# A change to a kernel

A Trainium2 kernel in raw Bass. Each change is traced through the code before it is run; then its result is given, and at the end why.

## The inputs

The reference program's inputs, by name, type and shape:

~~~text
dense_ctx: float32 [512, 16]
ids: int32 [512, 50]
tbl_0: float32 [1250, 300]
tbl_1: float32 [12500, 300]
tbl_2: float32 [1250, 300]
tbl_3: float32 [1250, 300]
tbl_4: float32 [1000, 300]
tbl_5: float32 [1000, 300]
tbl_6: float32 [1250, 300]
tbl_7: float32 [12500, 300]
tbl_8: float32 [12500, 300]
tbl_9: float32 [1250, 300]
tbl_10: float32 [1000, 300]
tbl_11: float32 [1250, 300]
tbl_12: float32 [12500, 300]
tbl_13: float32 [1000, 300]
tbl_14: float32 [1250, 300]
tbl_15: float32 [1250, 300]
tbl_16: float32 [1250, 300]
tbl_17: float32 [1250, 300]
tbl_18: float32 [1250, 300]
tbl_19: float32 [12500, 300]
tbl_20: float32 [1000, 300]
tbl_21: float32 [1000, 300]
tbl_22: float32 [1250, 300]
tbl_23: float32 [1250, 300]
tbl_24: float32 [1000, 300]
tbl_25: float32 [1000, 300]
tbl_26: float32 [1250, 300]
tbl_27: float32 [12500, 300]
tbl_28: float32 [1250, 300]
tbl_29: float32 [1000, 300]
tbl_30: float32 [1000, 300]
tbl_31: float32 [1000, 300]
tbl_32: float32 [1000, 300]
tbl_33: float32 [1000, 300]
tbl_34: float32 [1250, 300]
tbl_35: float32 [1000, 300]
tbl_36: float32 [1000, 300]
tbl_37: float32 [1250, 300]
tbl_38: float32 [1000, 300]
tbl_39: float32 [1250, 300]
tbl_40: float32 [1000, 300]
tbl_41: float32 [1000, 300]
tbl_42: float32 [1000, 300]
tbl_43: float32 [1250, 300]
tbl_44: float32 [1250, 300]
tbl_45: float32 [1250, 300]
tbl_46: float32 [1000, 300]
tbl_47: float32 [1000, 300]
tbl_48: float32 [1000, 300]
tbl_49: float32 [1000, 300]
r_label_embedding: float32 [512, 200, 300]
W_top1: float32 [216, 512]
b_top1: float32 [512]
W_top2: float32 [512, 256]
b_top2: float32 [256]
W_top3: float32 [256, 1]
L0_rec_w1: float32 [300, 8]
L0_rec_b1: float32 [8]
L0_rec_w2: float32 [8, 1]
L0_rec_w3: float32 [300, 8]
L0_rec_b3: float32 [8]
L0_rec_w4: float32 [8, 1]
L0_rec_w5: float32 [600, 300]
L0_rec_b5: float32 [300]
L0_rec_w6: float32 [300, 300]
L0_rec_b6: float32 [300]
L0_rec_w7: float32 [44850, 300]
L0_rec_b7: float32 [300]
L0_rec_w8: float32 [600, 300]
L0_rec_b8: float32 [300]
L0_rec_v: float32 [300, 4]
~~~

## The kernel

This version passes the check below. Parts that the changes do not touch are left out, as marked.

~~~python
from contextlib import ExitStack
import numpy as np
import concourse.bass as bass
from concourse import mybir
F32 = mybir.dt.float32
I32 = mybir.dt.int32
ALU = mybir.AluOpType
ACT = mybir.ActivationFunctionType
AX = mybir.AxisListType
P = 128
B, F, E, K = 512, 50, 300, 200
T = 8
C = 4
BT = B // P
EC, ECH = 3, E // 3
# ... lines 16 to 19 left out
DG = 5
ROUNDS = E // 2 // DG
LEFT, PERIOD = 2 * P, 45
WINDOWS = [(s, DG * (r + 1) + P * s) for r in range(ROUNDS) for s in range(2)]
WINDOWS += [(2, LEFT + DG * (m + 1)) for m in range(PERIOD // DG)]
# ... lines 25 to 27 left out
LAST = [[(0, 140), (0, 145), (0, 150), (1, 91), (1, 103)], [(0, 140), (0, 145), (0, 150), (1, 115), (1, 127)]]
LAST_ROW = [LEFT, LEFT + RUN]
WN = len(WINDOWS)
UNITS_OF_W7 = WN + len(LAST)
HD = 464
assert LEFT + 2 * RUN - 1 + E // 2 < HD and ROUNDS * DG * 2 == E
def tiles_of(u):
    return DG if u < WN else len(LAST[u - WN])
def rows_of(u, k):
    return P if u < WN else (RUN * DG, RIM * ARC)[LAST[u - WN][k][0]]
JOIN, ALONE = 40, 44
def alone(t):
    return [(WN + n, t, t + 1) for n in range(len(LAST))]
VISITS = ([(u, 0, 1) for u in range(JOIN)] + [(u, 0, 2) for u in range(JOIN, WN)] + alone(0)
          + [(u, 1, 3) for u in range(JOIN)] + alone(1)
          + [(u, 2, 3) for u in range(JOIN, ALONE)] + [(u, 2, 4) for u in range(ALONE, WN)] + alone(2)
# ... lines 44 to 46 left out
SR = 3
TILES = [(v, t) for v, (_, lo, hi) in enumerate(VISITS) for t in range(lo, hi)]
ENDS = np.cumsum([hi - lo for _, lo, hi in VISITS]).tolist()
BEGUN = np.concatenate([[0], np.cumsum([tiles_of(VISITS[v][0]) for v, _ in TILES])])
DONE = [max(x for x, (_, n) in enumerate(TILES) if n == t) for t in range(BT)]
FILLS, FILL_OF = [], {}
for v, visit in enumerate(VISITS):
    u = visit[0]
    if u % 2 and u < WN and VISITS[v - 1] == (u - 1,) + visit[1:]:
# ... lines 56 to 59 left out
def fill_parts(f):
    return 1 if VISITS[FILLS[f][0]][0] < WN else 2
def fill_count(f):
    return 16 * sum(fill_parts(n) for n in range(f % SR, f + 1, SR))
def later(x, n):
    return int(np.searchsorted(BEGUN, BEGUN[min(x, len(TILES))] + n))
def place(m):
    return int(np.searchsorted(BEGUN, m, "right")) - 1
GB = 64
FP = F // 2
GN = 5
NB = FP // GN
GROUPS = B // GB
SLOTS = 60
# ... lines 74 to 79 stand in the diff
CHUNKS = BT * LC
SBUFS, TBUFS = 8, 11
MORE = 56
BIG = (1, 7, 8, 12, 19, 27)
ORDER = BIG + tuple(f for f in range(F) if f not in BIG)
def pair_order():
    p = np.arange(P)
    row = np.zeros((2, UNITS_OF_W7, DG, P), int)
    for u in range(UNITS_OF_W7):
        for k in range(tiles_of(u)):
            if u < WN:
                s, begin = WINDOWS[u]
                row[0, u, k] = k + (P * s + p if s < 2 else LEFT + p % PERIOD)
                row[1, u, k] = begin + p
            else:
                kind, step = LAST[u - WN][k]
                if kind == 0:
                    n = LAST_ROW[u - WN] + p // DG
                    row[0, u, k], row[1, u, k] = n + p % DG, n + step
                else:
                    n = EDGE + p // ARC
                    row[0, u, k], row[1, u, k] = n, n + step + p % ARC
    i, j = row % E
    there, seen = np.zeros(i.shape, bool), np.zeros((E, E), bool)
    for u in range(UNITS_OF_W7):
        for k in range(tiles_of(u)):
            for n in range(rows_of(u, k)):
                lo, hi = sorted((i[u, k, n], j[u, k, n]))
                there[u, k, n] = lo < hi and not seen[lo, hi]
                seen[lo, hi] = True
    assert there.sum() == PAIRS
    return i, j, there
def label_slot(c):
    if c < MORE:
        return c % SBUFS, c // SBUFS + 1
    n, turn = (c - MORE) % TBUFS, (c - MORE) // TBUFS + 1
    return n, turn + (MORE // SBUFS if n < SBUFS else 0)
def chunk_before(c):
    mine = label_slot(c)[0]
    earlier = [n for n in range(c) if label_slot(n)[0] == mine]
# ... lines 120 to 124 left out
AHEAD = 2
VECTOR, TENSOR, SCALAR = {}, {}, {}
def place_attention():
    def vector(x, *step):
        VECTOR.setdefault(x, []).append(step)
    def tensor(x, *step):
        TENSOR.setdefault(x, []).append(step)
# ... lines 132 to 136 left out
    def weighed(x, j, b):
        vector(x, "weights", j, b)
        tensor(later(x, 4), "sum", j, b)
    def divided(x, j):
        vector(x, "rden", j, 0)
        scalar(x, "q", j, 0)
        tensor(later(x, 8), "transpose", j, 0)
        scalar(later(x, 8), "qT", j, 0)
# ... lines 145 to 154 stand in the diff
            end = place(m - 1)
            scalar(end, "abs", j, b)
            if b == NB - 1:
                scalar(end, "exp", j, 0)
            if j == AHEAD:
# ... lines 160 to 165 stand in the diff
                weighed(place(half), j - 1, 2 * b - 3)
                weighed(end, j - 1, 2 * b - 2)
            if b == 4:
                divided(end, j - 1)
# ... lines 170 to 178 stand in the diff
    u, lo, hi = VISITS[v]
# ... lines 180 to 196 stand in the diff
place_labels()
LABEL_X = {c: x for x, c in LABELS_AT.items()}
CHAIN, TOWER = {}, {}
for t in range(BT - 1):
    CHAIN[later(DONE[t], 4)] = (t, 0)
    CHAIN[later(DONE[t], 9)] = (t, 1)
for t in range(BT):
    for half, steps in enumerate(((0, 1), (2, 3, 4, 5))):
        c = LC * t + LC // 2 * (half + 1) - 1
        if c in LABEL_X:
            for n, step in enumerate(steps):
                x = later(LABEL_X[c], 24 + 12 * n)
                if t == 0:
                    x = max(x, later(DONE[1], 60 + 24 * half + 12 * n))
                if x < len(TILES):
                    TOWER[x] = (t, step)
def build(nc, a, out):
    with ExitStack() as ctx:
# ... lines 215 to 218 left out
        def sem(name):
            return ctx.enter_context(nc.semaphore(name))
        def chunks(ap):
            return ap.rearrange("p (c b) -> p c b", b=P)
        stream = sb("stream", [P, SLOTS, EW])
        sflat = stream[:, :, :].rearrange("p n e -> p (n e)")
        raw = sb("raw", [P, RAWS, DG * E])
        rflat = raw[:, :, :].rearrange("p s n -> p (s n)")
        first = sb("first", [P, BT, KINDS * DG, P])
        flat0, flat1 = (first[:, 2 * n:2 * n + 2, :, :].rearrange("p t k n -> p (t k n)") for n in range(2))
        second = sb("second", [P, SR, 2, 2 * P])
        cross = sb("cross", [P, CR, DG, P])
# ... lines 231 to 236 stand in the diff
        at = 2 * P + 2 * (E + 1)
        w6T = flat0[0:ECH, at:at + EC * E].rearrange("p (c e) -> p c e", c=EC)
        b6 = flat0[0:ECH, at + EC * E:at + EC * E + EC]
        at = UNITS_OF_W7 * DG * C
        vi, vj = (flat1[:, n * at:(n + 1) * at].rearrange("p (n c) -> p n c", c=C) for n in range(2))
        wt1 = flat0[0:KZ, 0:2 * H1].rearrange("p (c n) -> p c n", c=2)
        wt2 = flat0[:, 2 * H1:2 * H1 + 4 * H2].rearrange("p (c n) -> p c n", c=4)
        at = 2 * H1 + 4 * H2
        wt1c, ctxT = flat0[0:CTX, at:at + H1], flat0[0:CTX, at + H1:at + H1 + B]
        w8 = sb("w8", [ECH, 2 * EC, E])
        hT = sb("hT", [ECH, EC, B])
        g = sb("g", [P, UNITS_OF_W7 * DG])
        ident = sb("ident", [P, P])
        mask = sb("mask", [P, GB])
        b5 = sb("b5", [ECH, EC])
        brow = sb("brow", [1, 2, E])
        ones = sb("ones", [1, P])
        side = sb("side", [P, 1])
# ... lines 255 to 260 stand in the diff
        ids = sb("ids", [P, GROUPS * FP], I32)
        idx = sb("idx", [P, GROUPS * FP], I32)
        absum = room[:, 2 * E + 12 * FP:2 * E + 14 * FP].rearrange("p (a n) -> p a n", a=2)
        padrow = room[:, 2 * E + 14 * FP:2 * E + 15 * FP]
        padded = sb("padded", [P, FP], I32)
# ... lines 266 to 270 left out
        qT = sb("qT", [ECH, EC, 2, P])
# ... lines 272 to 274 left out
        f7T = qT[:, 1:, :, :].rearrange("p c s b -> p (c s b)")[:, 0:EC * P].rearrange("p (c b) -> p c b", c=EC)
# ... lines 276 to 281 left out
        acc = pb("acc", [P, BT, 512])
        xp = pb("xp", [P, 4, 512])
        o8p = xp[:, 3, 0:E]
        ajunk = o8p
        s_ids = sem("ids_loaded")
        s_pre = sem("score_weights_loaded")
        s_v = sem("v_loaded")
        s_wa = sem("early_weights_loaded")
        s_top = sem("top_weights_loaded")
# ... lines 291 to 296 stand in the diff
        s_last = sem("last_second_factors_loaded")
        s_sc = sem("w7_scaled")
        s_lab = [sem(f"labels_loaded_{n}") for n in range(TBUFS)]
        s_out = sem("out_written")
# ... lines 301 to 311 left out
        s_ms = sem("mask_steps")
        s_mx = sem("max_ready")
        s_pr = sem("softmax_exp_ready")
        s_shr = sem("shrink_ready")
# ... lines 316 to 321 stand in the diff
        s_qT = sem("qT_ready")
        s_hx = sem("h_product")
        s_h = sem("hT_ready")
        s_fo = sem("folded_weights_summed")
        s_fe = sem("folded_weights_ready")
        s_cr = sem("cross_ready")
# ... lines 328 to 344 left out
        h_rows = nc.dram_tensor("h_rows", (HD, B), F32, kind="Internal").ap()
        engines = ctx.enter_context(nc.Block())
        def labels(c):
            n = label_slot(c)[0]
            n, size = HOMES[n] if n < SBUFS else n, LK * E
            if n < 6:
                return sflat[:, n * LK * EW:n * LK * EW + size]
            if n == 6:
                return early[:, 0:size]
            if n == 7:
                return spare[:, :]
# ... lines 356 to 361 stand in the diff
            return s_gat[slot(j, n)], 16 * ((FP * j + n) // SLOTS + 1)
        def fields(j, part):
            if j != HALVED:
                return 0, FP
            return (GN * FRONT, FP) if part else (0, GN * FRONT)
        def turn(j, part):
            return j + (j > HALVED or part)
# ... lines 369 to 378 stand in the diff
            sp.dma_start(w12, a["w24"]).then_inc(s_pre, 16)
            sp.dma_start(wsw, a["w13"]).then_inc(s_pre, 16)
            sp.dma_start(vi, a["vi"]).then_inc(s_v, 16)
            sp.dma_start(vj, a["vj"]).then_inc(s_v, 16)
            sp.dma_start(w5, a["w5"].rearrange("(c p) e -> p c e", p=ECH)).then_inc(s_wa, 16)
            sp.dma_start(w6T, a["w6T"].rearrange("(c p) e -> p c e", p=ECH)).then_inc(s_wa, 16)
            sp.dma_start(b6, a["b6"]).then_inc(s_wa, 16)
            sp.dma_start(b5[:, :], a["b5"]).then_inc(s_wa, 16)
            sp.dma_start(w8[:, :, :], a["w8"].rearrange("(c p) e -> p c e", p=ECH)).then_inc(s_wa, 16)
# ... lines 388 to 391 left out
                    sp.wait_ge(s_cf, ENDS[v - RAWS])
                sp.dma_start(raw[:, v % RAWS, :], a["w7"][VISITS[v][0]]).then_inc(s_raw[v % RAWS], 16)
            def second_load(f):
                v = FILLS[f][0]
# ... lines 396 to 406 stand in the diff
                        src[1:1] = [[(WINDOWS[u + 1][1] - begin) * B, 2]]
                    to = second[:, f % SR, 0:2, 0:w] if n == 2 else second[:, f % SR, 0, 0:w]
                    sp.dma_start(to, bass.AP(h_rows.tensor, begin * B + lo * P, src)).then_inc(s_se[f % SR], 16)
                else:
                    sp.dma_start(second[0:RUN * DG, f % SR, 0, 0:P],
                                 h_rows_from(LAST_ROW[u - WN], lo, (1, RUN), (1, DG))).then_inc(s_se[f % SR], 16)
                    sp.dma_start(second[0:RIM * ARC, f % SR, 1, 0:P],
                                 h_rows_from(EDGE, lo, (1, RIM), (0, ARC))).then_inc(s_se[f % SR], 16)
            for v in range(RAWS):
# ... lines 416 to 422 stand in the diff
                    .then_inc(s_fi[t][s], 16)
            def first_left(t):
                for at, count in ((0, PERIOD), (PERIOD, PERIOD), (2 * PERIOD, 36), (2 * PERIOD + 36, 2)):
                    sp.dma_start(first[at:at + count, t, 2 * DG:3 * DG, :],
                                 h_rows_from(LEFT + at % PERIOD, t, (1, count), (1, DG))).then_inc(s_fi[t][2], 16)
            def label_load(c):
                n = label_slot(c)[0]
                before = chunk_before(c)
                if before is not None:
                    sp.wait_ge(s_lu, before + 1)
# ... lines 433 to 448 stand in the diff
                if FILL_OF[v] == (filled, 0):
                    second_load(filled)
                    filled += 1
                w7_load(v)
                now, earlier = ENDS[v - RAWS], ENDS[v - RAWS - 1] if v > RAWS else 0
                for t in range(1, BT):
                    if earlier < later(H_AT[t], 5) <= now:
                        h_out(t)
                    if earlier < later(H_AT[t], 10) <= now:
                        sp.wait_ge(s_hp[t], 16)
                        sp.wait_ge(s_hw[t], 32)
                        first_plain(t, 0)
# ... lines 461 to 469 stand in the diff
                    sp.wait_ge(s_cr, DONE[1] + 1)
                    sp.dma_start(wt1, a["wt1"][0:K, :].rearrange("(c p) n -> p c n", p=KZ)).then_inc(s_top, 16)
                    sp.dma_start(wt1c, a["wt1"][K:K + CTX, :]).then_inc(s_top, 16)
# ... lines 473 to 477 left out
                while sent >= SBUFS and sent - SBUFS in LABEL_X and sent < MORE + SBUFS \
                        and later(LABEL_X[sent - SBUFS], 8) <= now:
                    label_load(sent)
                    sent += 1
            for c in range(sent, CHUNKS):
                if label_slot(c) == (SBUFS, 1):
                    sp.wait_ge(s_cf, len(TILES))
                if label_slot(c) == (TBUFS - 1, 1):
                    sp.wait_ge(s_cr, len(TILES))
                label_load(c)
            sp.wait_ge(s_out, 16 * BT)
        @engines.gpsimd
        def _(pool):
            pool.memset(ident[:, :], 0.0).then_inc(s_ident, 1)
            pool.memset(ones[:, :], 1.0).then_inc(s_ident, 1)
            pool.wait_ge(s_ident, 2)
            pool.affine_select(out=ident[:, :], in_=ident[:, :], compare_op=ALU.not_equal, fill=1.0, base=0,
                               pattern=[[-1, P]], channel_multiplier=1).then_inc(s_ident, 1)
            pool.wait_ge(s_idx, 1)
# ... lines 497 to 515 stand in the diff
                                src = h_rows_from(LAST_ROW[n] + step, t, (1, RUN), (0, DG))
# ... lines 517 to 523 stand in the diff
                t = c // LC
                pool.wait_ge(s_o8t, 2 * t + 1)
                n, turn = label_slot(c)
                pool.wait_ge(s_lab[n], 16 * turn)
                for k in range(LK - pool_rows(c), LK):
                    sl = labels(c)[:, k * E:(k + 1) * E]
                    ins = pool.tensor_tensor(sl, sl, o8[:, t % 2, :], ALU.mult)
                ins.then_inc(s_lp, 1)
        @engines.vector
        def _(dve):
# ... lines 534 to 537 left out
            dve.tensor_scalar(idx[:, :], ids[:, :], 2.0, side[:, 0:1], ALU.mult, ALU.add).then_inc(s_idx, 1)
            dve.memset(padrow[:, :], PAD)
            dve.memset(stream[:, :, E:E + 1], 1.0)
# ... lines 541 to 544 left out
            dve.tensor_tensor(mask[:, :], ident[:, 0:GB], ident[:, GB:P], ALU.add).then_inc(s_mask, 1)
            dve.wait_ge(s_v, 32)
            dve.tensor_tensor(vi, vi, vj, ALU.mult).then_inc(s_gp, 1)
            dve.wait_ge(s_gp, 1)
            dve.tensor_reduce(g[:, :], vi, AX.X, ALU.add).then_inc(s_g, 1)
            dve.wait_ge(s_wsc, 2)
            def score(j, n):
                dve.wait_ge(*gathered(j, n))
                for a2 in range(2):
                    m = 2 * (FP * j + n) + a2
                    if m >= 2:
                        dve.wait_ge(s_sco, m - 1)
                    dve.scalar_tensor_tensor(junk[:, a2, :], stream[:, slot(j, n), 0:E], 1.0, wsc[:, a2, 0:E],
                                             ALU.mult, ALU.mult, accum_out=sa[:, j % 2, a2, n:n + 1]).then_inc(s_sco, 1)
            def maximum(j, part=0):
                (lo, hi), n = fields(j, part), turn(j, part)
                dve.wait_ge(s_abs, FP * j + hi)
                dve.tensor_scalar(padded[:, lo:hi], absum[:, j % 2, lo:hi], 0.0, None, ALU.is_equal).then_inc(s_ms, 1)
                dve.wait_ge(s_ms, 6 * n + 1)
                dve.wait_ge(s_e1, n + 1)
                for s in range(2):
                    dve.copy_predicated(es[:, j % 2, s, lo:hi], padded[:, lo:hi], padrow[:, lo:hi]).then_inc(s_ms, 1)
                dve.wait_ge(s_ms, 6 * n + 3)
                dve.tensor_reduce(nm[:, :], es[:, j % 2, :, lo:hi], AX.X, ALU.max).then_inc(s_ms, 1)
                dve.wait_ge(s_ms, 6 * n + 4)
                for here, there in ((slice(0, GB), slice(GB, P)), (slice(GB, P), slice(0, GB))):
                    if lo:
                        dve.scalar_tensor_tensor(swap[here, :], nm[there, :], -1.0, nmax_front[there, :], ALU.mult,
                                                 ALU.min).then_inc(s_ms, 1)
                    else:
                        dve.tensor_scalar(swap[here, :], nm[there, :], -1.0, None, ALU.mult).then_inc(s_ms, 1)
                dve.wait_ge(s_ms, 6 * n + 6)
                if n:
                    dve.wait_ge(s_pr, n)
                to = nmax_front if hi < FP else nmax
                dve.scalar_tensor_tensor(to[:, :], nm[:, :], -1.0, swap[:, :], ALU.mult, ALU.min).then_inc(s_mx, 1)
            def shrink_front():
                dve.wait_ge(s_shr, 2)
                dve.wait_ge(s_ws, NB * HALVED + FRONT)
                dve.tensor_scalar(xp[:, HALVED % 2, 0:E + 1], xp[:, HALVED % 2, 0:E + 1], shrink[:, 0:1], None, ALU.mult)\
                    .then_inc(s_shrunk, 1)
            def weights(j, b):
                q = NB * j + b
                if b == 0 or (j, b) == (HALVED, FRONT):
                    dve.wait_ge(s_pr, turn(j, int(b > 0)) + 1)
                if q >= STS:
                    dve.wait_ge(s_ws, q - STS + 1)
                shape = [P, GN, 2, GB]
# ... lines 593 to 607 stand in the diff
                    s = WINDOWS[u][0]
                    if (t, s) not in taken:
                        taken.add((t, s))
                        dve.wait_ge(s_fi[t][s], (16, 16, 4 * 16)[s])
                    other, n = second[:, f % SR, sub, (t - lo) * P:(t - lo + 1) * P], scaled(v)
                    ins = dve.tensor_tensor(cross[:, x % CR, 0:n, :], first[:, t, DG * s:DG * s + n, :],
                                            other.unsqueeze(1).broadcast_to([P, n, P]), ALU.mult)
                    for k in range(n, DG):
                        ins = dve.scalar_tensor_tensor(cross[:, x % CR, k, :], first[:, t, DG * s + k, :],
                                                       g[:, DG * u + k:DG * u + k + 1], other, ALU.mult, ALU.mult)
                    ins.then_inc(s_cr, 1)
                    return
# ... lines 620 to 626 stand in the diff
            for n in range(FP):
                score(0, n)
            for n in range(FP):
                score(1, n)
# ... lines 631 to 634 left out
                if n == GN * FRONT:
# ... lines 636 to 642 left out
            for b in range(FRONT, NB):
# ... lines 644 to 656 left out
            def label_chunk(c):
# ... lines 658 to 660 left out
                n, turn = label_slot(c)
                dve.wait_ge(s_lab[n], 16 * turn)
                for k in range(LK - pool_rows(c)):
                    sl = labels(c)[:, k * E:(k + 1) * E]
                    at = c % LC * LK + k
                    ins = dve.tensor_tensor_reduce(sl, sl, o8p, 1.0, 0.0, ALU.mult, ALU.add, z[:, t % 2, at:at + 1])
                ins.then_inc(s_lu, 1)
            done = 0
            for x in range(len(TILES)):
                cross_tile(x)
                for step, j, b in VECTOR.get(x, ()):
                    if step == "score":
                        score(j, b)
                    elif step == "max":
# ... lines 675 to 680 stand in the diff
                    label_chunk(LABELS_AT[x])
                    done += 1
            for c in range(done, CHUNKS):
                label_chunk(c)
        @engines.scalar
        def _(act):
            def abs_sums(j, lo, hi):
                for n in range(lo, hi):
                    m = FP * j + n
# ... lines 690 to 692 left out
                    act.activation(ajunk, stream[:, slot(j, n), 0:E], ACT.Abs, accum_out=absum[:, j % 2, n:n + 1])\
                        .then_inc(s_abs, 1)
            def exponentials(j, part=0):
                lo, hi = fields(j, part)
                act.wait_ge(s_sco, 2 * (FP * j + hi))
                for s in range(2):
                    ins = act.activation(es[:, j % 2, s, lo:hi], sa[:, j % 2, s, lo:hi], ACT.Exp, bias=wsc[:, s, E:E + 1])
                ins.then_inc(s_e1, 1)
# ... lines 701 to 707 stand in the diff
                        half = slice(s * GB, (s + 1) * GB)
                        act.activation(shrink[half, :], nmax_front[half, s:s + 1], ACT.Exp, bias=nmax[half, s:s + 1],
                                       scale=-1.0).then_inc(s_shr, 1)
                to = nmax_front if hi < FP else nmax
                for s in range(2):
                    ins = act.activation(pr[:, j % 2, s, lo:hi], es[:, j % 2, s, lo:hi], ACT.Exp, bias=to[:, s:s + 1])
                ins.then_inc(s_pr, 1)
            def take_q(j):
                act.wait_ge(s_rd, j + 1)
                if j:
                    act.wait_ge(s_qx, j)
                act.activation(q_sb[:, :], xp[:, j % 2, 0:E], ACT.Copy, scale=rden[:, j % 2:j % 2 + 1]).then_inc(s_q, 1)
# ... lines 720 to 738 stand in the diff
                for k in range(scaled(v)):
                    tile = raw[0:rows_of(u, k), v % RAWS, k * E:(k + 1) * E]
                    act.activation(tile, tile, ACT.Copy, scale=g[0:rows_of(u, k), DG * u + k:DG * u + k + 1])\
                        .then_inc(s_sc, 1)
            def folded():
                act.wait_ge(s_fo, 1)
                for m in range(EC):
                    act.activation(w8[:, m, :], xp[0:ECH, m, 0:E], ACT.Copy).then_inc(s_fe, 1)
# ... lines 747 to 750 left out
            abs_sums(0, 20, FP)
# ... lines 752 to 758 left out
            abs_sums(1, 1 + 6 * LEAD, GN * FRONT)
            exponentials(1, 0)
            abs_sums(1, GN * FRONT, GN * FRONT + 2)
            softmax(1, 0)
            abs_sums(1, GN * FRONT + 2, 20)
# ... lines 764 to 766 left out
            abs_sums(1, 23, FP)
            exponentials(1, 1)
            softmax(1, 1)
            take_q(AHEAD - 1)
            take_qT(AHEAD - 1)
            take_h(AHEAD // 2 - 1)
            def chain(t, step):
                if step == 0:
                    act.wait_ge(s_cf, DONE[t] + 1)
# ... lines 776 to 780 left out
                else:
# ... lines 782 to 784 left out
                    act.activation(f7T[:, :, :], chunks(xp[0:ECH, 2, 0:EC * P]), ACT.Copy).then_inc(s_f7T, 1)
            def label_sums(c):
# ... lines 787 to 790 left out
                for k in range(LK - pool_rows(c), LK):
                    sl = labels(c)[:, k * E:(k + 1) * E]
                    at = c % LC * LK + k
                    ins = act.activation(sl, sl, ACT.Copy, accum_out=z[:, t % 2, at:at + 1])
                ins.then_inc(s_la, 1)
            def take_z(t, c):
# ... lines 797 to 799 left out
                act.activation(zT[:, c, :], xp[0:KZ, 0, c * P:(c + 1) * P], ACT.Copy).then_inc(s_zT, 1)
            def take_h1(t):
# ... lines 802 to 804 left out
                for m in range(4):
                    ins = act.activation(h1T[:, m, :], xp[:, 1, m * P:(m + 1) * P], ACT.Relu, bias=bt1[:, m:m + 1])
                ins.then_inc(s_h1, 1)
            def take_h2(t):
# ... lines 809 to 811 left out
                for m in range(2):
                    ins = act.activation(h2T[:, m, :], xp[:, 2, m * P:(m + 1) * P], ACT.Relu, bias=bt2[:, m:m + 1])
                ins.then_inc(s_h2, 1)
            def take_y(t):
# ... lines 816 to 818 left out
                act.activation(y_sb[:, t % 2, :], xp[0:1, 0, 2 * P:3 * P], ACT.Copy).then_inc(s_y, 1)
# ... lines 820 to 832 left out
            for x in range(len(TILES)):
# ... lines 834 to 838 left out
                for step, j, b in SCALAR.get(x, ()):
                    if step == "abs":
                        abs_sums(j, GN * b, GN * (b + 1))
                    elif step == "exp":
                        exponentials(j)
                    elif step == "softmax":
                        softmax(j)
                    elif step == "q":
                        take_q(j)
                    elif step == "qT":
# ... lines 849 to 856 left out
            for step in range(2):
                chain(BT - 1, step)
# ... lines 859 to 867 left out
            for step in range(2, 6):
                tower(BT - 1, step)
        @engines.tensor
        def _(pe):
# ... lines 872 to 877 left out
            for m in range(EC):
                for c in range(EC):
                    pe.matmul(xp[0:ECH, m, 0:E], w6T[:, c, m * ECH:(m + 1) * ECH], w8[:, c, :],
                              start=c == 0, stop=c == EC - 1)
            pe.matmul(acc[0:1, 3, 0:E], ones[:, 0:1], brow[:, 1, :], start=True, stop=False)
            for c in range(EC):
                ins = pe.matmul(acc[0:1, 3, 0:E], b6[:, c:c + 1], w8[:, c, :], start=False, stop=c == EC - 1)
            ins.then_inc(s_fo, 1)
            pe.wait_ge(s_wsc, 2)
            pe.wait_ge(s_fe, EC + 1)
            for t in range(BT):
                pe.matmul(acc[:, t, 0:E], ones[:, :], brow[:, 0, :], start=True, stop=False, skip_group_check=True)
            def sum_batch(j, b):
                q = NB * j + b
                pe.wait_ge(s_st, q + 1)
                if b == 0 and j >= 2:
                    pe.wait_ge(s_q, j - 1)
                if (j, b) == (HALVED, FRONT):
                    pe.wait_ge(s_shrunk, 1)
                for n in range(GN):
                    ins = pe.matmul(xp[:, j % 2, 0:E + 1], st[:, q % STS, n, :, :].rearrange("p s b -> p (s b)"),
# ... lines 899 to 908 stand in the diff
                    ins = pe.transpose(xp[0:ECH, 2, c * P:(c + 1) * P], q_sb[:, c * ECH:(c + 1) * ECH], ident[:, :])
                ins.then_inc(s_qx, 1)
            def h_products(t):
# ... lines 912 to 920 stand in the diff
                sum_batch(1, b)
                if b == 1:
# ... lines 923 to 928 stand in the diff
                pe.wait_ge(s_cr, x + 1)
                for k in range(tiles_of(u)):
                    if t == lo and k < scaled(v):
                        pe.wait_ge(s_sc, SCALED[v] + k + 1)
                    rows = rows_of(u, k)
                    ins = pe.matmul(acc[:, t, 0:E], cross[0:rows, x % CR, k, :], raw[0:rows, v % RAWS, k * E:(k + 1) * E],
                                    start=False, stop=x == DONE[t] and k == tiles_of(u) - 1, skip_group_check=True)
                ins.then_inc(s_cf, 1)
            def chain_transposes(t):
                pe.wait_ge(s_f7s, t + 1)
                for c in range(EC):
                    ins = pe.transpose(xp[0:ECH, 2, c * P:(c + 1) * P], o8[:, t % 2, c * ECH:(c + 1) * ECH], ident[:, :])
                ins.then_inc(s_f7x, 1)
            def chain_products(t):
                pe.matmul(acc[:, t, 0:E], ones[:, :], brow[:, 1, :], start=True, stop=False, skip_group_check=True)
                for c in range(EC):
                    pe.matmul(acc[:, t, 0:E], hT[:, c, t * P:(t + 1) * P], w8[:, c, :], start=False, stop=False,
                              skip_group_check=True)
                pe.wait_ge(s_f7T, t + 1)
                for c in range(EC):
                    ins = pe.matmul(acc[:, t, 0:E], f7T[:, c, :], w8[:, EC + c, :], start=False, stop=c == EC - 1,
                                    skip_group_check=True)
                ins.then_inc(s_o8, 1)
            def tower(t, step):
                if step in (0, 2):
# ... lines 954 to 960 left out
                    pe.transpose(xp[0:KZ, 0, c * P:(c + 1) * P], z[:, t % 2, c * KZ:(c + 1) * KZ], ident[:, :])\
                        .then_inc(s_zx, 1)
                if step == 0:
# ... lines 964 to 967 left out
                    for m in range(4):
                        ms = slice(m * P, (m + 1) * P)
                        pe.matmul(xp[:, 1, ms], wt1c[:, ms], ctxT[:, t * P:(t + 1) * P], start=m == 0, stop=False,
                                  skip_group_check=True)
                if step in (1, 3):
                    c = step // 2
                    pe.wait_ge(s_zT, 2 * t + c + 1)
                    for m in range(4):
                        ms = slice(m * P, (m + 1) * P)
                        ins = pe.matmul(xp[:, 1, ms], wt1[:, c, ms], zT[:, c, :], start=False, stop=c == 1,
                                        skip_group_check=True)
                    if c == 1:
                        ins.then_inc(s_m1, 1)
                if step == 4:
# ... lines 982 to 984 left out
                    for m in range(2):
                        for c in range(4):
                            ins = pe.matmul(xp[:, 2, m * P:(m + 1) * P], wt2[:, c, m * P:(m + 1) * P], h1T[:, c, :],
                                            start=c == 0, stop=c == 3)
                    ins.then_inc(s_m2, 1)
                if step == 5:
# ... lines 991 to 993 left out
                    for c in range(2):
                        ins = pe.matmul(xp[0:1, 0, 2 * P:3 * P], wt3[:, c:c + 1], h2T[:, c, :], start=c == 0, stop=c == 1)
                    ins.then_inc(s_m3, 1)
            for x in range(len(TILES)):
                multiply(x)
# ... lines 999 to 1004 stand in the diff
                        h_products(j)
                if x in CHAIN:
                    t, part = CHAIN[x]
# ... lines 1008 to 1013 left out
            chain_transposes(BT - 1)
            chain_products(BT - 1)
            for t in range(BT):
# ... lines 1017 to 1019 left out
def layout(inputs):
    f = {k: np.ascontiguousarray(v) for k, v in inputs.items()}
    i, j, there = pair_order()
    lo, hi = np.minimum(i, j), np.maximum(i, j)
    grid = np.where(there, lo * (2 * E - 1 - lo) // 2 + hi - lo - 1, PAIRS)
    w7 = np.concatenate([f["L0_rec_w7"], np.zeros((1, E), np.float32)])
    d = {}
    for n in range(FP):
        pair = [f[f"tbl_{m}"] for m in ORDER[2 * n:2 * n + 2]]
        both = np.zeros((max(len(x) for x in pair), 2, E), np.float32)
# ... lines 1030 to 1035 left out
    ids = f["ids"][:, list(ORDER)].reshape(GROUPS, GB, FP, 2)
    d["ids"] = ids.transpose(3, 1, 0, 2).reshape(P, GROUPS * FP)
    d["w13"] = np.stack([np.concatenate([f[f"L0_rec_w{n}"].T, f[f"L0_rec_b{n}"][:, None]], 1) for n in (1, 3)], 1)
    d["w24"] = np.stack([np.repeat(f[f"L0_rec_w{n}"], P, 1) for n in (2, 4)], 1)
    d["w5"], d["w6T"], d["w8"] = f["L0_rec_w5"], f["L0_rec_w6"].T, f["L0_rec_w8"]
    for n in (5, 6):
        d[f"b{n}"] = f[f"L0_rec_b{n}"].reshape(EC, ECH).T
    for n in (7, 8):
        d[f"b{n}"] = f[f"L0_rec_b{n}"]
    d["lab"] = f["r_label_embedding"].reshape(BT, P, LC, LK * E).transpose(0, 2, 1, 3).reshape(BT * LC, P, LK * E)
# ... lines 1046 to 1050 left out
    return {k: np.ascontiguousarray(x) for k, x in d.items()}
def kernel(**inputs):
# ... lines 1053 to 1055 left out
    arrays = layout({k: np.asarray(v) for k, v in inputs.items()})
    aps = {k: nc.dram_tensor(f"in_{k}", v.shape, mybir.dt.from_np(v.dtype), kind="ExternalInput").ap()
           for k, v in arrays.items()}
    out = nc.dram_tensor("out_y", (B, 1), F32, kind="ExternalOutput").ap()
    build(nc, aps, out)
    r = run_bass_kernel_spmd(nc, [{f"in_{k}": v for k, v in arrays.items()}], core_ids=[0])
    return r.results[0]["out_y"]
~~~

## The check

Each version is built for the chip and then run in the instruction-level simulator with its race detector on. The run must end, and the outputs must be finite and agree with the reference within bounds. A version can fail by a data race, a semaphore race, a deadlock, NaN or inf, wrong values, a read of memory that it has not written, or a refusal by the build. The simulator fills memory that was never written with NaN and refuses most reads of bytes that still belong to an earlier tile.

## Change 1, to the kernel above

~~~diff
--- before.py
+++ after.py
@@ -74,6 +74,9 @@
 BATCHES = SLOTS // GN
 EW = E + 2
 STS = 2
+BY_VECTOR = 4
+def adds(j, n=FP):
+    return 2 * (FP * (j - BY_VECTOR) + n)
 HALVED, FRONT = 1, 3
 LK = 10
 LC = K // LK
@@ -145,10 +148,16 @@
         if j % 2:
             tensor(later(x, 16), "h", j // 2, 0)
             scalar(later(x, 16), "h", j // 2, 0)
+    def added(x, count, j):
+        for n in range(FP):
+            vector(later(x, n * count // FP), "add", j, n)
+        end = later(x, count)
+        tensor(later(end, 2), "halves", j, 0)
+        return end
     m = 0
     for j in range(AHEAD, GROUPS):
+        size = 9 if j < 2 * AHEAD else 11 if j <= BY_VECTOR else 25
         for b in range(NB):
-            size = 9 if j < 2 * AHEAD else 11
             for n in range(GN):
                 vector(place(m + n * size // GN), "score", j, b * GN + n)
             half, m = m + size // 2, m + size
@@ -160,6 +169,10 @@
                 continue
             if b == 0:
                 maximum(end, j - 1)
+            if j > BY_VECTOR:
+                if b == 1:
+                    divided(later(added(place(half - size // 3), 11 * size // 3, j - 1), 6), j - 1)
+                continue
             if b == 1:
                 weighed(end, j - 1, 0)
             if b in (2, 3):
@@ -170,9 +183,7 @@
     j = GROUPS - 1
     x = place(m)
     maximum(later(x, 4), j)
-    for b in range(NB):
-        weighed(later(x, 10 + 6 * b), j, b)
-    divided(later(x, 50), j)
+    divided(later(added(later(x, 8), 60, j), 6), j)
 place_attention()
 BUSY = max(SCALAR)
 def scaled(v):
@@ -180,17 +191,19 @@
     return DG - 1 if u < WN and hi - lo == 1 and ENDS[v] <= BUSY else tiles_of(u)
 SCALED = np.concatenate([[0], np.cumsum([scaled(v) for v in range(len(VISITS))])]).tolist()
 H_AT = {t: min(x for x, steps in TENSOR.items() if ("h", t, 0) in steps) for t in range(1, BT)}
-SUMMED = {j: max(x for x, steps in TENSOR.items() if ("sum", j, NB - 1) in steps) for j in range(GROUPS - 3, GROUPS)}
-PREFETCH = [(SUMMED[GROUPS - 3] + 2, GROUPS - 3), (SUMMED[GROUPS - 3] + 8, GROUPS - 3),
-            (SUMMED[GROUPS - 2] + 2, GROUPS - 2), (SUMMED[GROUPS - 2] + 6, GROUPS - 2)]
-PREFETCH += [(H_AT[BT - 1] + 6 + 4 * n, GROUPS - 1) for n in range(SBUFS - len(PREFETCH))]
-HOMES = (7, 2, 3, 4, 5, 0, 1, 6)
+SUMMED = {j: max(x for x, steps in VECTOR.items() if ("add", j, FP - 1) in steps) for j in range(GROUPS - 3, GROUPS)}
+PREFETCH = [(SUMMED[GROUPS - 3] + 2, GROUPS - 3), (SUMMED[GROUPS - 2] + 2, GROUPS - 2), (SUMMED[GROUPS - 2] + 6, GROUPS - 2),
+            (max(SUMMED[GROUPS - 2] + 10, DONE[0] + 2), GROUPS - 2)]
+PREFETCH += [(SUMMED[GROUPS - 1] + 2 + 4 * n, GROUPS - 1) for n in range(SBUFS - 5)] + [(H_AT[BT - 1] + 6, GROUPS - 1)]
+HOMES = (2, 3, 4, 7, 5, 0, 1, 6)
 LABELS_AT = {}
 def place_labels():
     x = 0
     for c in range(CHUNKS):
         t = c // LC
         x = later(x, 13 if c < 2 * LC else 20) if c % LC else max(later(DONE[t], 18), later(x, 14))
+        if c == 0:
+            x = max(x, later(SUMMED[GROUPS - 1], 2))
         if t == BT - 1 or later(x, 8) >= len(TILES):
             return
         LABELS_AT[x] = c
@@ -231,6 +244,7 @@
         early = sb("early", [P, 2 * EC * E + STS * GN * P])
         w5 = early[0:ECH, 0:2 * EC * E].rearrange("p (c e) -> p c e", c=2 * EC)
         st = early[:, 2 * EC * E:].rearrange("p (r m s b) -> p r m s b", r=STS, m=GN, s=2)
+        qa = early[:, 2 * EC * E:2 * EC * E + 4 * (E + 1)].rearrange("p (r s e) -> p r s e", r=2, s=2)
         spare = sb("spare", [P, LK * E])
         w12 = flat0[0:T, 0:2 * P].rearrange("p (a n) -> p a n", a=2)
         wsw = flat0[0:T, 2 * P:2 * P + 2 * (E + 1)].rearrange("p (a n) -> p a n", a=2)
@@ -255,6 +269,7 @@
         wsc = sb("wsc", [P, 2, E + 1])
         room = sb("room", [P, 10 * P])
         last = room[:, :].rearrange("p (k b) -> p k b", b=P)
+        last_ahead = spare[:, 0:10 * P].rearrange("p (k b) -> p k b", b=P)
         junk = room[:, 0:2 * E].rearrange("p (n e) -> p n e", n=2)
         sa, es, pr = (room[:, 2 * E + 4 * FP * n:2 * E + 4 * FP * (n + 1)].rearrange("p (a s n) -> p a s n", a=2, s=2)
                       for n in range(3))
@@ -291,6 +306,8 @@
         s_gat = [sem(f"gathered_{n}") for n in range(SLOTS)]
         s_raw = [sem(f"w7_loaded_{n}") for n in range(RAWS)]
         s_hp = [sem(f"h_plain_written_{n}") for n in range(BT)]
+        s_top_rows = sem("h_of_first_windows_written")
+        s_first_round = sem("first_round_second_factors_loaded")
         s_hw = [sem(f"h_wrapped_written_{n}") for n in range(BT)]
         s_fi = [[sem(f"first_factors_loaded_{n}_{m}") for m in range(KINDS)] for n in range(BT)]
         s_se = [sem(f"second_factors_loaded_{n}") for n in range(SR)]
@@ -316,6 +333,8 @@
         s_shrunk = sem("front_sums_shrunk")
         s_st = sem("sum_weights_ready")
         s_ws = sem("batches_summed")
+        s_add = sem("vector_sum_steps")
+        s_hv = sem("halves_summed")
         s_rd = sem("rden_ready")
         s_q = sem("q_ready")
         s_qx = sem("q_transposed")
@@ -356,6 +375,8 @@
             if n < 10:
                 return rflat[:, (n - 8) * size:(n - 7) * size]
             return flat1[:, 0:size]
+        def h_bank(t, m):
+            return m if t == 0 else 2
         def slot(j, n):
             return (FP * j + n) % SLOTS
         def gathered(j, n):
@@ -369,10 +390,10 @@
         TOPS = 7
         def h_rows_from(row, t, *dims):
             return bass.AP(h_rows.tensor, row * B + t * P, [[step * B, n] for step, n in dims] + [[1, P]])
-        def last_buffers(n, kind):
+        def last_buffers(t, n, kind):
             ks = [k for k, (a, _) in enumerate(LAST[n]) if a == kind]
             at, rows = sum(len(LAST[m]) for m in range(n)) + ks[0], rows_of(WN + n, ks[0])
-            return last[0:rows, at:at + len(ks), :], rows, ks
+            return (last if t else last_ahead)[0:rows, at:at + len(ks), :], rows, ks
         @engines.sync
         def _(sp):
             sp.dma_start(ids[:, :], a["ids"]).then_inc(s_ids, 16)
@@ -396,11 +417,14 @@
                 u, lo, hi = VISITS[v]
                 if f >= SR:
                     sp.wait_ge(s_cr, ENDS[FILLS[f - SR][-1]])
-                for t in range(lo, hi):
-                    sp.wait_ge(s_hp[t], 16)
-                    sp.wait_ge(s_hw[t], 32)
+                if f >= SR:
+                    for t in range(lo, hi):
+                        sp.wait_ge(s_hp[t], 16)
+                        sp.wait_ge(s_hw[t], 32)
                 n, w = len(FILLS[f]), (hi - lo) * P
-                if u < WN:
+                if f == 0:
+                    sp.dma_start(second[:, 0, 1, 0:P], h_rows_from(WINDOWS[1][1], 0, (1, P))).then_inc(s_se[0], 16)
+                elif u < WN:
                     begin = WINDOWS[u][1]
                     src = [[B, P], [1, w]]
                     if n == 2:
@@ -416,7 +440,7 @@
                 w7_load(v)
             def h_out(t):
                 bs = slice(t * P, (t + 1) * P)
-                sp.wait_ge(s_h, t + 1)
+                sp.wait_ge(s_h, EC * (t + 1))
                 sp.dma_start(h_rows[0:E, bs].rearrange("(c p) b -> p c b", p=ECH), hT[:, :, bs]).then_inc(s_hp[t], 16)
             def first_plain(t, s):
                 sp.dma_start(first[:, t, DG * s:DG * (s + 1), :], h_rows_from(P * s, t, (1, P), (1, DG)))\
@@ -433,16 +457,22 @@
                     if shared(before + 1):
                         sp.wait_ge(s_la, shared(before + 1))
                 sp.dma_start(labels(c), a["lab"][c]).then_inc(s_lab[n], 16)
-            h_out(0)
+            for m in range(EC):
+                sp.wait_ge(s_h, m + 1)
+                sp.dma_start(h_rows[m * ECH:(m + 1) * ECH, 0:P], hT[:, m, 0:P])\
+                    .then_inc(s_top_rows if m < 2 else s_hp[0], 16)
             sp.wait_ge(s_wsc, 2)
             sp.wait_ge(s_fe, EC + 1)
             sp.wait_ge(s_g, 1)
+            sp.wait_ge(s_top_rows, 32)
+            sp.dma_start(second[:, 0, 0, 0:P], h_rows_from(WINDOWS[0][1], 0, (1, P))).then_inc(s_first_round, 16)
+            first_plain(0, 0)
             sp.wait_ge(s_hp[0], 16)
-            first_plain(0, 0)
             second_load(0)
             first_plain(0, 1)
             for f in range(1, SR):
                 second_load(f)
+            sp.wait_ge(s_hw[0], 32)
             first_left(0)
             sent, filled = 0, SR
             for v in range(RAWS, len(VISITS)):
@@ -461,9 +491,11 @@
                         first_plain(t, 1)
                         first_left(t)
                 while sent < SBUFS and PREFETCH[sent][0] <= now:
-                    sp.wait_ge(s_ws, NB * (PREFETCH[sent][1] + 1))
+                    sp.wait_ge(s_add, adds(PREFETCH[sent][1] + 1, 0))
                     if sent == SBUFS - 1:
-                        sp.wait_ge(s_hx, BT)
+                        sp.wait_ge(s_hx, EC * BT)
+                    if HOMES[sent] == SBUFS - 1:
+                        sp.wait_ge(s_cr, DONE[0] + 1)
                     label_load(sent)
                     sent += 1
                 if earlier < later(DONE[1], 1) <= now:
@@ -497,19 +529,24 @@
             for j in range(GROUPS):
                 for n in range(FP):
                     q = NB * j + n // GN
-                    if n % GN == 0 and q >= BATCHES:
+                    before, mine = divmod(q - BATCHES, NB)
+                    if n % GN == 0 and before >= BY_VECTOR:
+                        pool.wait_ge(s_add, adds(before, GN * (mine + 1)))
+                    elif n % GN == 0 and before >= 0:
                         pool.wait_ge(s_ws, q - BATCHES + 1)
                     pool.indirect_dma_start(stream[:, slot(j, n), 0:E], None, a[f"pair_{n}"],
                                             bass.IndirectOffsetOnAxis(idx[:, j * FP + n:j * FP + n + 1], 0))\
                         .then_inc(s_gat[slot(j, n)], 16)
             def last_load(t):
-                if t:
+                if t == 1:
+                    pool.wait_ge(s_add, adds(GROUPS, 0))
+                if t > 1:
                     pool.wait_ge(s_cr, DONE[t - 1] + 1)
                 pool.wait_ge(s_hp[t], 16)
                 pool.wait_ge(s_hw[t], 32)
                 for n in range(len(LAST)):
                     for kind in range(2):
-                        to, rows, ks = last_buffers(n, kind)
+                        to, rows, ks = last_buffers(t, n, kind)
                         for m, k in enumerate(ks):
                             step = LAST[n][k][1]
                             if kind == 0:
@@ -517,7 +554,6 @@
                             else:
                                 src = h_rows_from(EDGE + step, t, (1, RIM), (1, ARC))
                             pool.dma_start(to[:, m, :], src).then_inc(s_last, 16)
-            pool.wait_ge(s_ws, NB * GROUPS)
             for t in range(BT):
                 last_load(t)
             for c in range(len(LABEL_X), CHUNKS):
@@ -593,15 +629,36 @@
                 right = pr[:, j % 2, :, b * GN:(b + 1) * GN].rearrange("p s m -> p m s").unsqueeze(3).broadcast_to(shape)
                 left = mask[:, :].unsqueeze(1).unsqueeze(1).broadcast_to(shape)
                 dve.tensor_tensor(st[:, q % STS, :, :, :], left, right, ALU.mult).then_inc(s_st, 1)
+            def add(j, n):
+                if n == 0:
+                    dve.wait_ge(s_pr, turn(j, 0) + 1)
+                    if j < BY_VECTOR + 2:
+                        dve.wait_ge(s_ws, NB * BY_VECTOR)
+                    else:
+                        dve.wait_ge(s_hv, j - 1 - BY_VECTOR)
+                for s in range(2):
+                    row, weight = stream[:, slot(j, n), 0:E + 1], pr[:, j % 2, s, n:n + 1]
+                    if n:
+                        dve.wait_ge(s_add, adds(j, n) + s - 1)
+                        dve.scalar_tensor_tensor(qa[:, j % 2, s, :], row, weight, qa[:, j % 2, s, :], ALU.mult, ALU.add)\
+                            .then_inc(s_add, 1)
+                    else:
+                        dve.tensor_scalar(qa[:, j % 2, s, :], row, weight, None, ALU.mult).then_inc(s_add, 1)
             def denominator(j):
-                dve.wait_ge(s_ws, NB * (j + 1))
+                if j < BY_VECTOR:
+                    dve.wait_ge(s_ws, NB * (j + 1))
+                else:
+                    dve.wait_ge(s_hv, j + 1 - BY_VECTOR)
                 dve.reciprocal(rden[:, j % 2:j % 2 + 1], xp[:, j % 2, E:E + 1]).then_inc(s_rd, 1)
             taken = set()
             def cross_tile(x):
                 v, t = TILES[x]
                 u, lo, hi = VISITS[v]
                 f, sub = FILL_OF[v]
-                dve.wait_ge(s_se[f % SR], fill_count(f))
+                if v:
+                    dve.wait_ge(s_se[f % SR], fill_count(f))
+                else:
+                    dve.wait_ge(s_first_round, 16)
                 if x >= CR:
                     dve.wait_ge(s_cf, x - CR + 1)
                 if u < WN:
@@ -620,7 +677,7 @@
                 if u == WN:
                     dve.wait_ge(s_last, 16 * sum(len(n) for n in LAST) * (t + 1))
                 for kind in range(2):
-                    others, rows, ks = last_buffers(u - WN, kind)
+                    others, rows, ks = last_buffers(t, u - WN, kind)
                     by = second[0:rows, f % SR, kind, 0:P].unsqueeze(1).broadcast_to([rows, len(ks), P])
                     ins = dve.tensor_tensor(cross[0:rows, x % CR, ks[0]:ks[-1] + 1, :], others, by, ALU.mult)
                 ins.then_inc(s_cr, 1)
@@ -675,6 +732,8 @@
                         maximum(j)
                     elif step == "weights":
                         weights(j, b)
+                    elif step == "add":
+                        add(j, b)
                     else:
                         denominator(j)
                 if x in LABELS_AT:
@@ -701,7 +760,9 @@
             def softmax(j, part=0):
                 (lo, hi), n = fields(j, part), turn(j, part)
                 act.wait_ge(s_mx, n + 1)
-                if j >= 2:
+                if j >= BY_VECTOR + 2:
+                    act.wait_ge(s_add, adds(j - 1, 0))
+                elif j >= 2:
                     act.wait_ge(s_st, NB * (j - 1))
                 if lo:
                     for s in range(2):
@@ -720,19 +781,20 @@
             def take_qT(j):
                 act.wait_ge(s_qx, j + 1)
                 if j % 2 == 0 and j:
-                    act.wait_ge(s_hx, j // 2)
+                    act.wait_ge(s_hx, EC * (j // 2))
                 to = qT[:, :, :, j % 2 * GB:(j % 2 + 1) * GB].rearrange("p c s b -> p (c s) b")
                 act.activation(to, xp[0:ECH, 2, 0:EC * P].rearrange("p (n b) -> p n b", b=GB), ACT.Copy).then_inc(s_qT, 1)
             def take_h(t):
-                act.wait_ge(s_hx, t + 1)
+                bs, rest = slice(t * P, (t + 1) * P), HD - E - ECH
                 for m in range(EC):
-                    ins = act.activation(hT[:, m, t * P:(t + 1) * P], xp[0:ECH, 2, m * P:(m + 1) * P], ACT.Identity,
-                                         bias=b5[:, m:m + 1])
-                ins.then_inc(s_h, 1)
-                act.wait_ge(s_h, t + 1)
-                bs, rest = slice(t * P, (t + 1) * P), HD - E - ECH
-                act.dma_start(h_rows[E:E + ECH, bs], hT[:, 0, bs]).then_inc(s_hw[t], 16)
-                act.dma_start(h_rows[E + ECH:HD, bs], hT[0:rest, 1, bs]).then_inc(s_hw[t], 16)
+                    act.wait_ge(s_hx, EC * t + m + 1 if t == 0 else EC * (t + 1))
+                    act.activation(hT[:, m, bs], xp[0:ECH, h_bank(t, m), m * P:(m + 1) * P], ACT.Identity,
+                                   bias=b5[:, m:m + 1])\
+                        .then_inc(s_h, 1)
+                    if m:
+                        act.wait_ge(s_h, EC * t + m)
+                        to, rows = ((E, E + ECH), (E + ECH, HD))[m - 1], (ECH, rest)[m - 1]
+                        act.dma_start(h_rows[to[0]:to[1], bs], hT[0:rows, m - 1, bs]).then_inc(s_hw[t], 16)
             def scale(v):
                 u = VISITS[v][0]
                 act.wait_ge(s_raw[v % RAWS], 16 * (v // RAWS + 1))
@@ -899,10 +961,17 @@
                                     stream[:, slot(j, GN * b + n), 0:E + 1], start=b == n == 0,
                                     stop=b == NB - 1 and n == GN - 1, skip_group_check=True)
                 ins.then_inc(s_ws, 1)
+            def sum_halves(j):
+                pe.wait_ge(s_add, adds(j + 1, 0))
+                pe.wait_ge(s_q, j - 1)
+                for s in range(2):
+                    ins = pe.matmul(xp[s * GB:(s + 1) * GB, j % 2, 0:E + 1], mask[:, :], qa[:, j % 2, s, :], start=True,
+                                    stop=True, skip_group_check=True)
+                ins.then_inc(s_hv, 1)
             def transpose_q(j):
                 pe.wait_ge(s_q, j + 1)
                 if j % 2 == 0 and j:
-                    pe.wait_ge(s_h, j // 2)
+                    pe.wait_ge(s_h, EC * (j // 2))
                 if j % 2:
                     pe.wait_ge(s_qT, j)
                 for c in range(EC):
@@ -912,9 +981,9 @@
                 pe.wait_ge(s_qT, 2 * t + 2)
                 for m in range(EC):
                     for n in range(2 * EC):
-                        ins = pe.matmul(xp[0:ECH, 2, m * P:(m + 1) * P], w5[:, n, m * ECH:(m + 1) * ECH],
+                        ins = pe.matmul(xp[0:ECH, h_bank(t, m), m * P:(m + 1) * P], w5[:, n, m * ECH:(m + 1) * ECH],
                                         qT[:, n % EC, n // EC, :], start=n == 0, stop=n == 2 * EC - 1)
-                ins.then_inc(s_hx, 1)
+                    ins.then_inc(s_hx, 1)
             for b in range(NB):
                 sum_batch(0, b)
             for b in range(NB):
@@ -923,6 +992,11 @@
                     transpose_q(0)
             transpose_q(AHEAD - 1)
             h_products(0)
+            def idle_products(to, count):
+                for n in range(count):
+                    pe.matmul(to, ident[:, :], ident[:, :], start=True, stop=True, skip_group_check=True)
+            pe.wait_ge(s_h, 2)
+            idle_products(xp[:, 0, 0:P], 26)
             def multiply(x):
                 v, t = TILES[x]
                 u, lo, hi = VISITS[v]
@@ -999,6 +1073,8 @@
                 for step, j, b in TENSOR.get(x, ()):
                     if step == "sum":
                         sum_batch(j, b)
+                    elif step == "halves":
+                        sum_halves(j)
                     elif step == "transpose":
                         transpose_q(j)
                     else:
~~~

### Trace

1. Hunks in order.
 - `BY_VECTOR`, `adds`: a counter formula, 2 per field from group 4.
 - `place_attention`: `added`; `size` becomes 25 for j > 4; groups 4 to 7 use "add" and "halves".
 - `SUMMED`, `PREFETCH`, `HOMES`, `LABELS_AT`: label slots and times.
 - `qa` lies over `st`; `last_ahead` lies over `spare`; four new semaphores.
 - `h_bank`: PSUM banks 0, 1, 2 for t=0.
 - SP: h(0) leaves in three parts, under `s_top_rows` and `s_hp[0]`; fill 0 is split.
 - Pool: gather waits, and `last_load` waits.
 - Vector: `add`, `denominator`, and the waits of `cross_tile`.
 - Scalar: `softmax`, `take_qT`, `take_h`.
 - Tensor: `sum_halves`, `h_products`, `idle_products`.

2. Time base. WN = 60 + 9 = 69. Tiles 0–39 are t=0, 40–97 are t=0,1, and 98 and 99 are `alone(0)`, so DONE[0]=99. DONE[1]=181. Each tile adds 5 to BEGUN. At the start of j=5, m = 45+45+55 = 145; j=6 starts at 270, j=7 at 395, and the loop ends at 520. Group 4 adds cover 174–265, group 5 299–390 (x 59 to 77), group 6 424–515 (x 84 to 102). Group 7 has x=104, adds from 106 to 118, denominator at 120, transposes at 122, h at 124.

3. `qa` over `st`: 4·301 = 1204 floats, and `st` has 1280, so it fits. Could `qa` overwrite weights still in use? `add(j,0)` for j=4,5 does `dve.wait_ge(s_ws, NB * BY_VECTOR)`, 20, which means every weighted batch of groups 0–3 is summed. For j=6, `s_hv` ≥ 1 is `sum_halves(4)`; for j=7, ≥ 2 is `sum_halves(5)`. The right readers are named.

4. The accumulate chain. `add(4,1)`, s=0 waits `adds(4,1)+0-1` = 1, the first write of half 0; s=1 waits 2. `add(7,24)` waits 197 and 198, out of a total of 200. The Trainium skill warns that a same-engine read-after-write needs a semaphore; this wait supplies it. `pr` is awaited through `turn(j, 0) + 1`. The column E of ones was already read by earlier batches.

5. `sum_halves`: output partitions s·64 to s·64+63, lhsT `mask` [128,64], rhs `qa` [128,301], one bank. Does the second `start=True` clear the first half? The Trainium skill limits the zero region to the quadrants written, and 0–63 and 64–127 are separate quadrants, each with one matmul. Algebraically, `st` was mask times pr, so weighting first and applying `mask` second gives the same sum. Bank j%2 is free after `s_q` ≥ j-1, meaning `take_q(j-2)` is done.

6. `softmax` overwriting `pr[j%2]`: j=6 waits `adds(5,0)`=50, all of group 4; j=7 waits 100, group 5. j=4,5 keep `s_st`, 15 and 20. Correct.

7. Gathers. q=20+12=32 (group 6, n=10) gives before=4, mine=0 and waits `adds(4,5)`=10; `score(6,10)` sits near m=320, long after 174. Last trip q=39 gives 27 → (5,2), `adds(5,15)`=80, near x=70, while `score(7,20)` is near x=99. q<12 gives a negative `before` and no wait. No cycle.

8. DVE against PE. "halves" is at `later(end,2)`, one tile past `end`; the denominator at `later(end,6)` is two past. DVE stalling at end+2 has already produced cross tile end+1, so PE reaches the sum. The softmax's own placement lies in lines left out.

9. `last_load(1)` now drops the `s_cr` wait and adds to the same `s_last`. Could its increments meet the t=0 wait for 160? Pool first waits `adds(GROUPS,0)`=200. DVE reaches `add(7,24)` at x=118, after `cross_tile(98)` passed `s_last` ≥ 160. So t=1 loads start only when that wait has been met. The same 200 frees `room`: `junk`, `es`, `pr` and `absum` are finished. For t=2 the `s_cr` wait remains.

10. `spare`: `last_load(0)` writes it; label chunk 3 (home 7) waits `s_cr` ≥ 100, past tiles 98 and 99. Other homes: slots of group 5 are 5–29, of group 6 30–54, of group 7 55–59 and 0–19. Home 2 (20–29) waits group 5, homes 3 and 4 group 6, homes 5, 0 and 1 group 7. Home 6 covers `w5` and most of `qa` and waits `s_hx` ≥ 12, which comes after `sum_halves(7)`. The eight entries count 4+3+1.

11. The h(0) split. `s_top_rows`=32 covers rows 0–199; window 0 reads 5–132, `first_plain(0,0)` 0–131. After `s_hp[0]`, window 1 reads 133–260, fills 1 and 2 up to 270; no wrap row, so the dropped `s_hw` wait is not needed there, and `first_left` has it. Fill 0 gives `s_se[0]` 16 once, equal to `fill_count(0)`; tile 0 uses `s_first_round`. Pool waits only `s_hp[0]` and `s_hw[0]`: kind 0 reads from row 396 on. EDGE is left out, so kind 1 rows are not computed.

12. `take_h`: m=1 waits `s_h` ≥ 3t+1 and writes rows 300–399 from chunk 0; m=2 waits 3t+2 and writes 400–463 from 64 rows of chunk 1. Matches the old pair. Bank conflicts: for t=0 ACT reads bank 0 while PE writes bank 1. Then `pe.wait_ge(s_h, 2)` precedes `idle_products` and later sums into banks 0 and 1; bank 2 is protected by `s_h` ≥ 3 in `transpose_q(2)`. For t ≥ 1 all three parts share bank 2, and ACT waits 3(t+1). The other visible waits on `s_h` and `s_hx` were scaled by EC.

13. Attention now overlaps `CHAIN` of t=0 (x=100, 101). `f7T` lies on `qT`, and bank 2 is shared. `h_products(2)` ran near 84, so its reads precede the `f7T` write. Group 6's transposes at 107 follow `chain_products(0)` on PE, which itself waited `s_f7T`; `take_qT(6)` follows `s_qx`. So neither overwrites live data. Group 7 is later still.

14. `ajunk` shares bank 3 with `o8p`; the last `abs_sums` is at x=103. Chunk 0 is moved to 119 by `later(SUMMED[GROUPS - 1], 2)`. Where `o8p` is written is left out.

15. h(2) is at 84, later than before. SP issues `h_out(2)` once `now` ≥ 85, at visit 62+RAWS; fills for t=2 begin at visit 71. That holds for RAWS up to 8. RAWS itself is left out.

16. Weighing. Every printed new access has its wait; the riskiest is the early `last_load(1)` on shared `s_last`, closed by `pool.wait_ge(s_add, adds(GROUPS, 0))`. The remaining risk is in unseen lines (`o8p`, RAWS, EDGE). The forecast is that the version should pass.

Verdict before the run: it passes the check (chance of passing: 77 in 100).

### Result

The version passed the check. It also gave the right result on a Trainium2 chip.

## Why change 1 passed

A near version failed with a data race:

~~~text
PsumBankConflict: PSUM bank conflict (core 0): Activation READ(xp) and the earlier PE WRITE(xp) both use PSUM bank 6, partitions 0-31, and nothing orders them: the earlier instruction is PE instruction #91 and engine Activation is only synchronized with PE instructions through #81.
Prior Instruction I-7537 :  PE Matmult out=[dt.float32@xp_set+1280:[[2048, 100], [1, 128]]] in=[dt.float32@qT_set+128:[[768, 100], [1, 128]], dt.float32@early_set+1100:[[3080, 100], [1, 100]]] start_tensor_calc=False stop_tensor_calc=False tile_size=(128, 128) tile_position=(0, 0) 
[cut]
~~~

From that version to this one:

~~~diff
--- before.py
+++ after.py
@@ -376,4 +376,6 @@
                 return rflat[:, (n - 8) * size:(n - 7) * size]
             return flat1[:, 0:size]
+        def h_bank(t, m):
+            return m if t == 0 else 2
         def slot(j, n):
             return (FP * j + n) % SLOTS
@@ -786,6 +788,7 @@
                 bs, rest = slice(t * P, (t + 1) * P), HD - E - ECH
                 for m in range(EC):
-                    act.wait_ge(s_hx, EC * t + m + 1)
-                    act.activation(hT[:, m, bs], xp[0:ECH, 2, m * P:(m + 1) * P], ACT.Identity, bias=b5[:, m:m + 1])\
+                    act.wait_ge(s_hx, EC * t + m + 1 if t == 0 else EC * (t + 1))
+                    act.activation(hT[:, m, bs], xp[0:ECH, h_bank(t, m), m * P:(m + 1) * P], ACT.Identity,
+                                   bias=b5[:, m:m + 1])\
                         .then_inc(s_h, 1)
                     if m:
@@ -979,5 +982,5 @@
                 for m in range(EC):
                     for n in range(2 * EC):
-                        ins = pe.matmul(xp[0:ECH, 2, m * P:(m + 1) * P], w5[:, n, m * ECH:(m + 1) * ECH],
+                        ins = pe.matmul(xp[0:ECH, h_bank(t, m), m * P:(m + 1) * P], w5[:, n, m * ECH:(m + 1) * ECH],
                                         qT[:, n % EC, n // EC, :], start=n == 0, stop=n == 2 * EC - 1)
                     ins.then_inc(s_hx, 1)
@@ -993,5 +996,6 @@
                 for n in range(count):
                     pe.matmul(to, ident[:, :], ident[:, :], start=True, stop=True, skip_group_check=True)
-            idle_products(xp[:, 1, 0:P], 26)
+            pe.wait_ge(s_h, 2)
+            idle_products(xp[:, 0, 0:P], 26)
             def multiply(x):
                 v, t = TILES[x]
~~~

The easiest place to break was the first h block. The change makes `ins.then_inc(s_hx, 1)` fire per chunk m, so Activation starts on one chunk while PE still writes the next. For t = 0 `h_bank` gives chunks 0, 1 and 2 banks 0, 1 and 2 of `xp`. For later t all chunks share bank 2, and `act.wait_ge(s_hx, EC * t + m + 1 if t == 0 else EC * (t + 1))` holds Activation for all three.

The near version kept every chunk in `xp` bank 2 and still waited `EC * t + m + 1`. Its message fits: `xp_set+1280` is 2·512 + 256, chunk m = 2; `early_set+1100` is 3·300 + 200, so n = 3. That is matmul 15 of the block, counted from 0. PE #81 is ten earlier, matmul 5, the last of chunk 0, if the numbering is consecutive. The Activation read is therefore likely chunk 0 of t = 0.

The rule stands in the message and the Trainium skill's PSUM page: two engines may not touch one bank and quadrant unordered, even at different columns. `pe.wait_ge(s_h, 2)` also keeps `idle_products` off bank 0 until chunks 0 and 1 are read.

The trace in hindsight. The forecast was right. Step 12 decided it: it separated "ACT reads bank 0 while PE writes bank 1" at t = 0 from the full wait of 3(t+1) at later t, and it named the `s_h` waits that guard banks 0 and 2. Step 16 ranked `last_load(1)` as the riskiest access; the near run points to the banks of step 12.



Steps 8, 11, 14 and 15 left the softmax placement, EDGE, the write of `o8p` and RAWS to lines left out. The pass settles these in the simulator, and the right result on the chip agrees.

To carry over. When a change signals parts of a PSUM result one by one, so that another engine reads early parts while PE writes later ones, check that each part has its own bank or quadrants, or that the reads and the writes to the shared bank are ordered, for example by a reader that waits for every write to it.
